# A change to a kernel

A Trainium2 kernel in raw Bass. Each change is traced through the code before it is run; then its result is given, and at the end why.

## The inputs

From the reference program:

~~~python
kernel_name = 'mk_seq_preln_d1_jaxref_r4_c3c013'
~~~

The reference program's inputs, by name, type and shape:

~~~text
L0_attn_x: float32 [4, 2048, 512]
L0_attn_time_maa_k: float32 [1, 1, 512]
L0_attn_time_maa_v: float32 [1, 1, 512]
L0_attn_time_maa_r: float32 [1, 1, 512]
L0_attn_time_maa_g: float32 [1, 1, 512]
L0_attn_time_decay: float32 [32, 1]
L0_attn_time_faaaa: float32 [32, 1]
L0_attn_Wr: float32 [512, 512]
L0_attn_Wk: float32 [512, 512]
L0_attn_Wv: float32 [512, 512]
L0_attn_Wg: float32 [512, 512]
L0_attn_Wo: float32 [512, 512]
L0_attn_gamma: float32 [512]
L0_attn_beta: float32 [512]
L0_ffn_W0: float32 [2048, 512]
L0_ffn_bias0: float32 [2048]
L0_ffn_W1: float32 [512, 2048]
L0_ffn_bias1: float32 [512]
~~~

## The kernel

This version passes the check below. Parts that the changes do not touch are left out, as marked.

~~~python
from contextlib import ExitStack
import numpy as np
import concourse.bass as bass
from concourse import mybir
F32, F16, I32 = mybir.dt.float32, mybir.dt.float16, mybir.dt.int32
ALU = mybir.AluOpType
ACT = mybir.ActivationFunctionType
AX = mybir.AxisListType
P = 128
C = 512
H, N = 32, 16
G = C // P
HID = 2048
Q = 64
BT, NT = 256, 2
NCH = BT // Q
T = 2048
NH = HID // P
UNITS = 16
RING = 5
LN_EPS = 1e-5
GN_EPS = 1e-5 * 144
KS = 2.0 ** 10
ATT_S = 2.0 ** -5
STATE_S = 2.0 ** -7
YG_S = 2.0 ** -1
EXP_BITS = 0x7F800000
RSQRT_MAGIC = 0x5F3759DF
def due(count):
    return not isinstance(count, int) or count > 0
RSQRT_STEPS = 11
def rsqrt_step(eng, k, done, at, x, y, t):
    if k > 0:
        eng.wait_ge(done, at + k)
    if k == 0:
        op = eng.tensor_scalar(t.bitcast(I32), x.bitcast(I32), 1, None, ALU.logical_shift_right)
    elif k == 1:
        op = eng.tensor_scalar(y.bitcast(I32), t.bitcast(I32), -1.0, float(RSQRT_MAGIC), ALU.mult, ALU.add)
    elif k % 3 == 2:
        op = eng.tensor_tensor(t, y, y, ALU.mult)
    elif k % 3 == 0:
        op = eng.scalar_tensor_tensor(out=t, in0=t, scalar=-0.5, in1=x, op0=ALU.mult, op1=ALU.mult)
# ... lines 43 to 257 stand in the diff
    return ap.rearrange("p (h d) -> p h d", h=H)
def program(nc, ctx, a, consts, x, out, wd, nb):
    def sb(name, shape, dt=F32, own=ctx):
        return own.enter_context(nc.sbuf_tensor(name, shape, dt))
    def ps(name, shape, dt=F32):
        return ctx.enter_context(nc.psum_tensor(name, shape, dt))
    def sem(name):
        return ctx.enter_context(nc.semaphore(name))
    maas = [a[f"L0_attn_time_maa_{m}"] for m in "krvg"]
    weights = [a[f"L0_attn_W{m}"] for m in "krvgo"]
    decay, bonus, gamma, beta = (a[f"L0_attn_{v}"] for v in ("time_decay", "time_faaaa", "gamma", "beta"))
    W0, W1 = a["L0_ffn_W0"], a["L0_ffn_W1"]
    def x_rows(x, n):
        return x[NT * n:NT * n + NT, :, :].rearrange("t p c -> p t c")
    ident = sb("ident", [P, P])
    ident16 = sb("ident16", [P, P], F16)
# ... lines 274 to 279 stand in the diff
    wb = sb("wb", [P, H])
    wk = sb("wk", [P, H])
    ws = sb("ws", [P, G])
    wsf = sb("wsf", [P, G])
    flag = sb("flag", [P, nb + 1])
    gam = sb("gam", [P, G])
    bet = sb("bet", [P, G])
    gn_eps = sb("gn_eps", [P, 1])
    half_rho_g = sb("half_rho_g", [P, 1])
    out_scale = sb("out_scale", [P, 1])
    b0 = sb("b0", [P, NH])
    b1 = sb("b1", [P, C])
    xa = sb("xa", [P, NT, C])
    bn = sb("bn", [P, NT, 6])
    mv = sb("mv", [P, NT, 2])
    ln_a, ln_r, ln_t, ln_n = (sb(f"ln_{c}", [P, NT]) for c in "artn")
    xnT = sb("xnT", [P, G, BT + 1])
    dx = sb("dx", [P, G, BT])
    mixf = sb("mixf", [P, 2, G, BT])
    mix = sb("mix", [P, 2, 2, G, BT], F16)
# ... lines 300 to 306 stand in the diff
    s_w = [sem(f"s_w{t}") for t in range(RING)]
    s_e0, s_n, s_x, s_t = (sem(f"s_{v}") for v in ("e0", "n", "x", "t"))
    s_bn, s_ln, s_xn, s_X, s_xT, s_carry, s_dx, s_mix, s_mh, s_ml = (
        sem(f"s_{v}") for v in ("bn", "ln", "xn", "X", "xT", "carry", "dx", "mix", "mh", "ml"))
    s_pK, s_pR, s_pG, s_pV, s_kh, s_kl, s_rh, s_rl = (
        sem(f"s_{v}") for v in ("pK", "pR", "pG", "pV", "kh", "kl", "rh", "rl"))
    s_vh, s_vl, s_vw, s_vwh, s_vwl, s_kt, s_kN, s_tg, s_gT = (
        sem(f"s_{v}") for v in ("vh", "vl", "vw", "vwh", "vwl", "kt", "kN", "tg", "gT"))
    s_sc, s_am, s_ah, s_al, s_av, s_in, s_kv, s_km, s_S, s_wsf, s_Sh, s_Sl, s_Sw, s_yi, s_y = (
        sem(f"s_{v}") for v in ("sc", "am", "ah", "al", "av", "in", "kv", "km", "S", "wsf", "Sh", "Sl", "Sw", "yi", "y"))
    s_sq, s_gs, s_gn, s_yn, s_yT, s_af, s_yg, s_ygh, s_ygl, s_Wo, s_x1, s_zero = (
        sem(f"s_{v}") for v in ("sq", "gs", "gn", "yn", "yT", "af", "yg", "ygh", "ygl", "Wo", "x1", "zero"))
    s_fbn, s_fln, s_xh, s_fT, s_fx, s_up, s_h, s_dn, s_e, s_o, s_frho = (
        sem(f"s_{v}") for v in ("fbn", "fln", "xh", "fT", "fx", "up", "h", "dn", "e", "o", "frho"))
    LN_STEPS = 2 * NT + 2 + RSQRT_STEPS
    LN_PER, GN_PER = 2 + RSQRT_STEPS, 1 + RSQRT_STEPS
    def dve_ln(eng, n, k):
        if k < NT:
            if k == 0:
                eng.wait_ge(s_xa, 16 * (n + 1))
            eng.bn_stats(bn[:, k, :], xa[:, k, :]).then_inc(s_bn, 1)
        elif k < 2 * NT:
            t = k - NT
            eng.wait_ge(s_bn, 2 * NT * n + t + 1)
            eng.bn_aggr(mv[:, t, :], bn[:, t, :]).then_inc(s_bn, 1)
        elif k == 2 * NT:
            eng.wait_ge(s_bn, 2 * NT * (n + 1))
            eng.tensor_scalar(ln_a[:, :], mv[:, :, 1], LN_EPS, None, ALU.add).then_inc(s_ln, 1)
        elif k <= 2 * NT + RSQRT_STEPS:
            at = LN_PER * n + 1
            if k == 2 * NT + 1:
                eng.wait_ge(s_ln, at)
            rsqrt_step(eng, k - 2 * NT - 1, s_ln, at, ln_a[:, :], ln_r[:, :], ln_t[:, :])
# ... lines 340 to 347 left out
    def dve_mix(eng, n, m, g):
        if g == 0:
            if m == 0:
                eng.wait_ge(s_dx, n + 1)
            before = 4 * n + m - 1
            if due(before):
                eng.wait_ge(s_ml, before)
        last = eng.scalar_tensor_tensor(out=mixf[:, m % 2, g, :], in0=dx[:, g, :], scalar=maa[:, m, g:g + 1],
                                        in1=xnT[:, g, 1:BT + 1], op0=ALU.mult, op1=ALU.add)
        if g == G - 1:
            last.then_inc(s_mix, 1)
    def act_norm(eng, n):
        eng.wait_ge(s_ln, LN_PER * (n + 1))
        for t in range(NT):
            eng.activation(xa[:, t, :], xa[:, t, :], ACT.Identity, bias=ln_n[:, t:t + 1],
                           scale=ln_r[:, t:t + 1]).then_inc(s_xn, 1)
    def act_xT(eng, n):
        if due(n):
            eng.wait_ge(s_dx, n)
            eng.wait_ge(s_mix, 4 * n)
        eng.wait_ge(s_carry, n + 1)
        for t in range(NT):
            eng.wait_ge(s_X, NT * n + t + 1)
            src = T32 if t else B[:, :]
            eng.activation(xnT[:, :, 1 + P * t:1 + P * t + P], src.rearrange("p (g t) -> p g t", g=G),
                           ACT.Copy).then_inc(s_xT, 1)
    def act_mix_hi(eng, n, m):
        eng.wait_ge(s_mix, 4 * n + m + 1)
        if m >= 2:
            eng.wait_ge((s_pK, s_pR)[m - 2], 2 * n + 2)
        elif due(2 * n):
            eng.wait_ge((s_pV, s_pG)[m], 2 * n)
        eng.activation(mix[:, m % 2, 0, :, :], mixf[:, m % 2, :, :], ACT.Copy).then_inc(s_mh, 1)
    def pool_mix_lo(eng, n, m):
        eng.wait_ge(s_mh, 4 * n + m + 1)
        eng.tensor_tensor(mix[:, m % 2, 1, :, :], mixf[:, m % 2, :, :], mix[:, m % 2, 0, :, :],
                          ALU.subtract).then_inc(s_ml, 1)
    def pe_X(eng, n, t):
        eng.wait_ge(s_xn, NT * n + t + 1)
        dst = T32 if t else B
# ... lines 388 to 418 stand in the diff
                eng.wait_ge(s_maa, 64)
                dve_dx(eng, 0)
# ... lines 421 to 539 stand in the diff
    rx = sb("rx", [P, 4, G, BT], F16)
    vbd = sb("vbd", [P, NT, 2, 2, 2, C // 2], F16)
    kN = sb("kN", [P, NT, 2, C], F16)
    vN = sb("vN", [P, NT, 2, 2, C // 2], F16)
    vw32 = sb("vw32", [P, C])
    vw = sb("vw", [P, NT, 2, C], F16)
    gT = sb("gT", [P, G, BT])
    att32 = sb("att32", [P, 2, C])
    att = sb("att", [P, 2, 2, 2 * C], F16)
# ... lines 549 to 551 left out
    Shl = sb("Shl", [P, 2, 2, C], F16)
# ... lines 553 to 555 left out
    gn_s, gn_a, gn_r, gn_t = (sb(f"gn_{c}", [P, NT, H]) for c in "sart")
    ygT = sb("ygT", [P, G, BT])
    yg = sb("yg", [P, 2, G, BT], F16)
# ... lines 559 to 562 left out
    xh = sb("xh", [P, NT, C], F16)
    xT = sb("xT", [P, G, BT], F16)
    hT = sb("hT", [P, NH, BT], F16)
    e16 = sb("e16", [P, NT, C], F16)
    sc = ps("sc", [P, 2, C])
    Y = ps("Y", [P, 2, C])
    F = ps("F", [P, 2, C])
    def in_step(n):
        return n < nb, 1 <= n <= nb, 2 <= n <= nb + 1, n + 1 < nb, 3 <= n <= nb + 2
    def pe_project_T(eng, out, w, n, m, half):
        for gg in range(2):
            g = 2 * half + gg
            for i, (a, b) in enumerate(PASSES):
                for kk in range(G):
                    mm = eng.matmul(out[:, gg * BT:(gg + 1) * BT], WT[:, w, a, kk, rows(g)],
# ... lines 578 to 619 left out
        for hl in range(2):
# ... lines 621 to 834 left out
    def dve_lo(eng, projected, dst, half):
        g2 = slice(2 * half, 2 * half + 2)
        return eng.scalar_tensor_tensor(out=dst[:, 1, g2, :], in0=projected.rearrange("p (g t) -> p g t", g=2),
                                        scalar=1.0 / KS, in1=dst[:, 0, g2, :], op0=ALU.mult, op1=ALU.subtract)
# ... lines 839 to 871 left out
        eng.scalar_tensor_tensor(out=x1[:, n % 2, t, :], in0=B[:, :], scalar=out_scale[:, 0:1],
                                 in1=x1[:, n % 2, t, :], op0=ALU.mult, op1=ALU.add).then_inc(s_x1, 1)
# ... lines 874 to 904 left out
        dst = kv[:, :].rearrange("p (g c) -> p g c", g=G)
        src = (Y[:, 1, :] if c % 2 else T32).rearrange("p (g c) -> p g c", g=G)
# ... lines 907 to 920 left out
        eng.scalar_tensor_tensor(out=gT[:, g2, :], in0=gT[:, g2, :], scalar=1.0,
                                 in1=B[:, :].rearrange("p (g t) -> p g t", g=2),
                                 op0=ALU.add, op1=ALU.mult).then_inc(s_gT, 1)
# ... lines 924 to 943 left out
        at = LN_PER * f + 1
# ... lines 945 to 948 left out
        eng.scalar_tensor_tensor(out=fl_n[:, :], in0=f_mv[:, :, 0], scalar=-1.0, in1=fl_r[:, :],
                                 op0=ALU.mult, op1=ALU.mult).then_inc(s_fln, 1)
# ... lines 951 to 1248 left out
    def sp_step(eng, n):
# ... lines 1250 to 1265 left out
        if late:
            eng.wait_ge(s_o, NT * (n - 2))
            eng.dma_start(x_rows(out, n - 3), x1[:, (n - 3) % 2, :, :]).then_inc(s_st, 16)
# ... lines 1269 to 1274 left out
        if tail:
            p = n - 1
            if due(p - 1):
                eng.wait_ge(s_st, 16 * (p - 1))
# ... lines 1279 to 1281 left out
        if n + 2 < nb:
            eng.wait_ge(s_X, NT * (n + 2))
            eng.dma_start(xa[:, :, :], x_rows(x, n + 2)).then_inc(s_xa, 16)
        if ff:
            for i in range(8, 16):
                sp_weights(eng, use + i)
    steps = range(nb + 3)
    with nc.Block() as block:
        @block.sync
# ... lines 1291 to 1296 stand in the diff
            for n in steps:
                sp_step(eng, n)
            eng.wait_ge(s_st, 16 * nb)
        @block.tensor
        def _(eng):
            eng.wait_ge(s_zero, 2)
            for n in steps:
                pe_step(eng, n)
        @block.vector
        def _(eng):
            eng.tensor_scalar(f_rho[:, :], f_rho[:, :], 1.0 / KS, None, ALU.mult).then_inc(s_frho, 1)
            eng.wait_ge(s_frho, 1)
            for n in steps:
                dve_step(eng, n)
        @block.scalar
        def _(eng):
            eng.wait_ge(s_frho, 1)
            for n in steps:
                act_step(eng, n)
        @block.gpsimd
        def _(eng):
            eng.memset(Sw[:, :], 0.0).then_inc(s_zero, 1)
            eng.memset(Shl[:, 0, :, :].rearrange("p a c -> p (a c)").bitcast(F32), 0.0).then_inc(s_zero, 1)
            for t in (kx, rx):
                eng.memset(t[:, :, :, :].rearrange("p q g t -> p (q g t)").bitcast(F32), 0.0)
            eng.memset(vbd[:, :, :, :, :, :].rearrange("p t c a b d -> p (t c a b d)").bitcast(F32), 0.0).then_inc(s_zero, 1)
            for n in steps:
                pool_step(eng, n)
def build(nc, a, consts, wd, out):
    tiles = lambda v: v.rearrange("b (t p) c -> (b t) p c", p=P)
    ntok = a["L0_attn_x"].shape[0] * a["L0_attn_x"].shape[1]
# ... lines 1328 to 1332 left out
def constants():
# ... lines 1334 to 1336 left out
    spread = 32 * (r % 4) + N * (r // Q) + r % Q // 4
# ... lines 1338 to 1347 left out
def kernel(**inputs):
# ... lines 1349 to 1351 left out
    arrays, aps, consts = {}, {}, {}
    for name in _INS:
        v = np.ascontiguousarray(inputs[name])
        arrays[f"in_{name}"] = v
        aps[name] = nc.dram_tensor(f"in_{name}", v.shape, mybir.dt.from_np(v.dtype), kind="ExternalInput").ap()
    for name, v in constants().items():
        v = np.ascontiguousarray(v)
        arrays[f"const_{name}"] = v
        consts[name] = nc.dram_tensor(f"const_{name}", v.shape, mybir.dt.from_np(v.dtype), kind="ExternalInput").ap()
    shape = inputs["L0_attn_x"].shape
    wd = nc.dram_tensor("w_dram", (UNITS, P, 4 * C), F16, kind="Internal").ap()
# ... lines 1363 to 1366 left out
~~~

## The check

Each version is built for the chip and then run in the instruction-level simulator with its race detector on. The run must end, and the outputs must be finite and agree with the reference within bounds. A version can fail by a data race, a semaphore race, a deadlock, NaN or inf, wrong values, a read of memory that it has not written, or a refusal by the build. The simulator fills memory that was never written with NaN and refuses most reads of bytes that still belong to an earlier tile.

## Change 1, to the kernel above

~~~diff
--- before.py
+++ after.py
@@ -43,215 +43,10 @@
     else:
         op = eng.scalar_tensor_tensor(out=y, in0=t, scalar=1.5, in1=y, op0=ALU.add, op1=ALU.mult)
     op.then_inc(done, 1)
-class WeightUnits:
-    def __init__(self, nc, ctx, tag, sources, slots, rounds, shares, centre=None, spread=()):
-        nu = len(sources)
-        self.sources, self.rounds, self.centre, self.nr = sources, rounds, centre, len(slots)
-        self.spread, self.full = spread, [16 * 8 if u in spread else 16 for u in range(nu)]
-        self.raw = [slots[u % len(slots)] for u in range(nu)]
-        self.junk = ctx.enter_context(nc.sbuf_tensor(f"{tag}junk", [P, C], F32))
-        self.bn = ctx.enter_context(nc.sbuf_tensor(f"{tag}bn", [P, nu, G, 6], F32))
-        self.mv = ctx.enter_context(nc.sbuf_tensor(f"{tag}mv", [P, nu, G, 2], F32))
-        self.sums = ctx.enter_context(nc.sbuf_tensor(f"{tag}sums", [P, nu, G], F32))
-        self.landed = [ctx.enter_context(nc.semaphore(f"{tag}landed{u}")) for u in range(nu)]
-        self.s_cent = ctx.enter_context(nc.semaphore(f"{tag}cent"))
-        self.s_sum = ctx.enter_context(nc.semaphore(f"{tag}sum"))
-        self.s_bn = ctx.enter_context(nc.semaphore(f"{tag}bns"))
-        self.nbn = 0
-        self.dve_units = [[u for u in r if u != centre][-share:] for r, share in zip(rounds, shares)]
-        self.act_units = [[u for u in r if u not in d and u != centre] + [u for u in r if u == centre]
-                          for r, d in zip(rounds, self.dve_units)]
-        self.act_order = [u for a in self.act_units for u in a]
-    def load(self, eng, u):
-        if u not in self.spread:
-            eng.dma_start(self.raw[u], self.sources[u].rearrange("(b p) c -> p b c", p=P)).then_inc(self.landed[u], 16)
-            return
-        rows = self.sources[u].rearrange("(b q h d) c -> h q d b c", b=G, h=2, d=N)
-        for h in range(2):
-            for q in range(4):
-                eng.dma_start(self.raw[u][Q * h + q:Q * h + Q:4], rows[h, q]).then_inc(self.landed[u], 16)
-    def act_squares(self, eng, k):
-        for u in self.act_units[k]:
-            eng.wait_ge(self.landed[u], self.full[u])
-            if u == self.centre:
-                eng.wait_ge(self.s_cent, 1)
-            for b in range(G):
-                before = self.act_order.index(u) * G + b
-                if due(before):
-                    eng.wait_ge(self.s_sum, before)
-                eng.activation(self.junk[:, :], self.raw[u][:, b, :], ACT.Square,
-                               accum_out=self.sums[:, u, b:b + 1]).then_inc(self.s_sum, 1)
-    def dve_squares(self, eng, k):
-        bn, mv, sums, units = self.bn, self.mv, self.sums, self.dve_units[k]
-        for u in units:
-            eng.wait_ge(self.landed[u], self.full[u])
-        for u in units:
-            for b in range(G):
-                eng.bn_stats(bn[:, u, b, :], self.raw[u][:, b, :]).then_inc(self.s_bn, 1)
-                self.nbn += 1
-        eng.wait_ge(self.s_bn, self.nbn)
-        for u in units:
-            for b in range(G):
-                eng.bn_aggr(mv[:, u, b, :], bn[:, u, b, :]).then_inc(self.s_bn, 1)
-                self.nbn += 1
-        eng.wait_ge(self.s_bn, self.nbn)
-        for u in units:
-            eng.tensor_tensor(sums[:, u, :], mv[:, u, :, 0], mv[:, u, :, 0], ALU.mult).then_inc(self.s_bn, 1)
-            self.nbn += 1
-        eng.wait_ge(self.s_bn, self.nbn)
-        for u in units:
-            eng.tensor_tensor(sums[:, u, :], sums[:, u, :], mv[:, u, :, 1], ALU.add).then_inc(self.s_bn, 1)
-            self.nbn += 1
-        eng.wait_ge(self.s_bn, self.nbn)
-        for u in units:
-            eng.tensor_scalar(sums[:, u, :], sums[:, u, :], float(C), None, ALU.mult).then_inc(self.s_bn, 1)
-            self.nbn += 1
-        eng.wait_ge(self.s_bn, self.nbn)
-    def wait_act_sum(self, eng, u):
-        if u in self.act_order:
-            eng.wait_ge(self.s_sum, self.act_order.index(u) * G + G)
-def load_weights(nc, tag, wu, cols, place, rho, scl, ident16, centring, load_first, load_last, s_const,
-                 begun=0, aside=None, stash=None, stashed=None, finish=None):
-    nu, nr, rounds, raw, landed, centre = len(cols), wu.nr, wu.rounds, wu.raw, wu.landed, wu.centre
-    with ExitStack() as own:
-        nat = own.enter_context(nc.sbuf_tensor(f"{tag}nat", [P, 2, 2, G, C], F16))
-        most = own.enter_context(nc.sbuf_tensor(f"{tag}most", [P, rho.shape[1]], F32))
-        tps = own.enter_context(nc.psum_tensor(f"{tag}tps", [P, 4, 2 * C], F16))
-        cps = tps[:, :, :].bitcast(F32)
-        s_cen = own.enter_context(nc.semaphore(f"{tag}cen"))
-        s_max = own.enter_context(nc.semaphore(f"{tag}max"))
-        s_all = own.enter_context(nc.semaphore(f"{tag}all"))
-        s_norm = own.enter_context(nc.semaphore(f"{tag}norm"))
-        s_scl = own.enter_context(nc.semaphore(f"{tag}scl"))
-        s_hi = own.enter_context(nc.semaphore(f"{tag}hi"))
-        s_lo = own.enter_context(nc.semaphore(f"{tag}lo"))
-        s_tr = own.enter_context(nc.semaphore(f"{tag}tr"))
-        s_evd = own.enter_context(nc.semaphore(f"{tag}evd"))
-        s_eva = own.enter_context(nc.semaphore(f"{tag}eva"))
-        def other(k, engine, eng):
-            if aside and aside[0] == k and engine in aside[1]:
-                aside[1][engine](eng)
-        def cspan(k):
-            cs = [cols[u] for u in rounds[k]]
-            return slice(min(cs), max(cs) + 1)
-        def evacuate(eng, u, hl, evacuated):
-            for half in range(2):
-                if due(4 * u + 2 * hl + half + 1): eng.wait_ge(s_tr, 4 * u + 2 * hl + half + 1)
-                out = place(u, hl, half)
-                src = tps[:, 2 * hl + half, :].rearrange("p (k b i) -> p k b i", k=2, b=G)
-                if hl:
-                    eng.activation(out, src, ACT.Copy).then_inc(evacuated, 1)
-                else:
-                    eng.tensor_copy(out, src).then_inc(evacuated, 1)
-        with nc.Block() as block:
-            @block.sync
-            def _(eng):
-                load_first(eng)
-                for u in sorted(range(begun, nu), key=lambda u: u != centre):
-                    if u >= nr:
-                        if due(u - nr + 1): eng.wait_ge(s_lo, u - nr + 1)
-                    wu.load(eng, u)
-                load_last(eng)
-                if stash:
-                    for u in range(nu):
-                        eng.wait_ge(s_evd, 2 * u + 2)
-                        eng.wait_ge(s_eva, 2 * u + 2)
-                        stash(eng, u)
-                    eng.wait_ge(stashed, 16 * nu)
-            @block.scalar
-            def _(eng):
-                other(0, "scalar", eng)
-                if not begun:
-                    wu.act_squares(eng, 0)
-                for k, units_k in enumerate(rounds):
-                    if due(k + 1): eng.wait_ge(s_all, k + 1)
-                    eng.activation(rho[:, cspan(k)], most[:, cspan(k)], ACT.Sqrt).then_inc(s_norm, 1)
-                    for u in units_k:
-                        if due(4 * k + 4): eng.wait_ge(s_scl, 4 * k + 4)
-                        if due(4 * (u - 2) + 4): eng.wait_ge(s_tr, 4 * (u - 2) + 4)
-                        eng.activation(nat[:, u % 2, 0, :, :], raw[u], ACT.Identity,
-                                                 scale=scl[:, cols[u]:cols[u] + 1]).then_inc(s_hi, 1)
-                        if u != units_k[0]:
-                            evacuate(eng, u - 1, 1, s_eva)
-                    evacuate(eng, units_k[-1], 1, s_eva)
-                    if k + 1 < len(rounds):
-                        other(k + 1, "scalar", eng)
-                        wu.act_squares(eng, k + 1)
-                if finish:
-                    finish["scalar"](eng)
-            @block.gpsimd
-            def _(eng):
-                other(0, "gpsimd", eng)
-                for k in range(len(rounds)):
-                    if due(cspan(k).stop): eng.wait_ge(s_max, cspan(k).stop)
-                    eng.partition_all_reduce(most[:, cspan(k)], most[:, cspan(k)], P,
-                                                        bass.bass_isa.ReduceOp.max).then_inc(s_all, 1)
-            @block.vector
-            def _(eng):
-                other(0, "vector", eng)
-                if centre is not None:
-                    eng.wait_ge(s_cen, 1)
-                    eng.tensor_copy(raw[centre], cps).then_inc(wu.s_cent, 1)
-                if not begun:
-                    wu.dve_squares(eng, 0)
-                for k, units_k in enumerate(rounds):
-                    for w in range(cspan(k).start, cspan(k).stop):
-                        us = [u for u in units_k if cols[u] == w]
-                        for u in us:
-                            wu.wait_act_sum(eng, u)
-                        eng.tensor_reduce(most[:, w:w + 1], wu.sums[:, us[0]:us[-1] + 1, :], AX.XY, ALU.max).then_inc(s_max, 1)
-                    if due(k + 1): eng.wait_ge(s_norm, k + 1)
-                    rk, sk = rho[:, cspan(k)], scl[:, cspan(k)]
-                    eng.tensor_scalar(rk, rk, 1e-12, None, ALU.max).then_inc(s_scl, 1)
-                    if due(4 * k + 1): eng.wait_ge(s_scl, 4 * k + 1)
-                    eng.tensor_scalar(rk.bitcast(I32), rk.bitcast(I32), EXP_BITS, None, ALU.bitwise_and).then_inc(s_scl, 1)
-                    if due(4 * k + 2): eng.wait_ge(s_scl, 4 * k + 2)
-                    eng.reciprocal(sk, rk).then_inc(s_scl, 1)
-                    if due(4 * k + 3): eng.wait_ge(s_scl, 4 * k + 3)
-                    eng.tensor_scalar(sk, sk, KS, None, ALU.mult).then_inc(s_scl, 1)
-                    if due(4 * k + 4): eng.wait_ge(s_scl, 4 * k + 4)
-                    for u in units_k:
-                        if u != units_k[0]:
-                            evacuate(eng, u - 1, 0, s_evd)
-                        if due(u + 1): eng.wait_ge(s_hi, u + 1)
-                        eng.scalar_tensor_tensor(
-                            out=nat[:, u % 2, 1, :, :].rearrange("p b c -> p (b c)"),
-                            in0=raw[u].rearrange("p b c -> p (b c)"),
-                            scalar=scl[:, cols[u]:cols[u] + 1],
-                            in1=nat[:, u % 2, 0, :, :].rearrange("p b c -> p (b c)"),
-                            op0=ALU.mult, op1=ALU.subtract).then_inc(s_lo, 1)
-                    evacuate(eng, units_k[-1], 0, s_evd)
-                    if k + 1 < len(rounds):
-                        other(k + 1, "vector", eng)
-                        wu.dve_squares(eng, k + 1)
-                if finish:
-                    finish["vector"](eng)
-            @block.tensor
-            def _(eng):
-                other(0, "tensor", eng)
-                eng.wait_ge(s_const, 32)
-                if centre is not None:
-                    eng.wait_ge(landed[centre], 16)
-                    for b in range(G):
-                        mm = eng.matmul(cps[:, b, :], centring, raw[centre][:, b, :], start=True, stop=True)
-                    mm.then_inc(s_cen, 1)
-                for u in range(nu):
-                    for k, units_k in enumerate(rounds):
-                        if k and u == units_k[0]:
-                            other(k, "tensor", eng)
-                    for hl in range(2):
-                        eng.wait_ge(s_lo if hl else s_hi, u + 1)
-                        for half in range(2):
-                            if due(u): eng.wait_ge(s_eva if hl else s_evd, 2 * (u - 1) + half + 1)
-                            for kk in range(2):
-                                for b in range(G):
-                                    k = 2 * half + kk
-                                    tr = eng.transpose(tps[:, 2 * hl + half, kk * C + b * P:kk * C + (b + 1) * P],
-                                                       nat[:, u % 2, hl, b, k * P:(k + 1) * P], ident16)
-                            tr.then_inc(s_tr, 1)
 PASSES = ((0, 0), (0, 1), (1, 0))
 STACK_PER = 16 * 3 * 4
 K_, R_, V_, G_, O_ = range(5)
+ATT_U, ALL_U, RAW_SLOTS, DONE_SLOTS = 5, 13, 11, 2
 def rows(t):
     return slice(P * t, P * t + P)
 def by_head(ap):
@@ -274,6 +69,7 @@
     WT = sb("WT", [P, 5, 2, G, C], F16)
     rho = sb("rho", [P, 5])
     f_rho = sb("f_rho", [P, 2])
+    ring = sb("ring", [P, RING, 2, 2 * C], F16)
     maa = sb("maa", [P, 4, G])
     wmask = sb("wmask", [P, NT * 8, Q])
     headmask = sb("headmask", [P, P])
@@ -300,7 +96,7 @@
     B = ps("B", [P, C])
     T16 = ps("T", [P, 2 * C], F16)
     T32 = T16[:, :].bitcast(F32)
-    s_ident, s_const, s_maa, s_tin, s_fin = (sem(f"s_{v}") for v in ("ident", "const", "maa", "tin", "fin"))
+    s_ident, s_const, s_maa, s_tin = (sem(f"s_{v}") for v in ("ident", "const", "maa", "tin"))
     s_xa, s_st, s_kx, s_rx, s_stash = (sem(f"s_{v}") for v in ("xa", "st", "kx", "rx", "stash"))
     s_xr = [sem(f"s_xr{t}") for t in range(2)]
     s_vbd = [sem(f"s_vbd{t}") for t in range(NT)]
@@ -388,31 +184,268 @@
         for g in range(G):
             tr = eng.transpose(dst[:, rows(g)], xa[:, t, rows(g)], ident[:, :])
         tr.then_inc(s_X, 1)
-    def attention_weights(early):
-        with ExitStack() as own:
-            raw = sb("raw", [P, 5, G, C], F32, own)
-            centring = sb("centring", [P, P], F32, own)
-            scl = sb("scl", [P, 5], F32, own)
-            wu = WeightUnits(nc, own, "a", weights, [raw[:, k, :, :] for k in range(5)], [[0, 1, 2, 3, 4]], [2], V_, (K_, R_))
-            def load_first(eng):
+    def prepare():
+        own = ctx.enter_context(ExitStack())
+        raw = sb("raw", [P, RAW_SLOTS, G, C], F32, own)
+        centring = sb("centring", [P, P], F32, own)
+        junk = sb("junk", [P, C], F32, own)
+        wbn = sb("wbn", [P, ALL_U, G, 6], F32, own)
+        wmv = sb("wmv", [P, ALL_U, G, 2], F32, own)
+        sums = sb("sums", [P, ALL_U, G], F32, own)
+        most = sb("most", [P, ATT_U + 2], F32, own)
+        scl = sb("scl", [P, ATT_U + 2], F32, own)
+        dist = sb("dist", [P, Q], F32, own)
+        after = sb("after", [P, Q], F32, own)
+        same = sb("same", [P, Q], F32, own)
+        ages = sb("ages", [P, 2], F32, own)
+        ep = sb("ep", [P, NT * 8], F32, own)
+        up = sb("up", [P, NT * 8], F32, own)
+        un = sb("un", [P, H], F32, own)
+        en = sb("en", [P, H], F32, own)
+        ec = sb("ec", [P, G], F32, own)
+        diag = sb("diag", [P, NT * 8, Q], F32, own)
+        tp = own.enter_context(nc.psum_tensor("tp", [P, 3, 2, C], F32))
+        landed = [own.enter_context(nc.semaphore(f"landed{u}")) for u in range(ALL_U)]
+        s_cen, s_cent, s_sum, s_wbn, s_max, s_all, s_norm, s_tr, s_hi, s_lo = (
+            own.enter_context(nc.semaphore(f"s_{v}")) for v in
+            ("cen", "cent", "sum", "wbn", "max", "all", "norm", "tr", "hi", "lo"))
+        s_scl = [own.enter_context(nc.semaphore(f"s_scl{k}")) for k in range(3)]
+        groups = (range(0, ATT_U), range(ATT_U, ATT_U + 4), range(ATT_U + 4, ALL_U))
+        places = (slice(0, ATT_U), slice(ATT_U, ATT_U + 1), slice(ATT_U + 1, ATT_U + 2))
+        rhos = (rho[:, :], f_rho[:, 0:1], f_rho[:, 1:2])
+        act_units = ((K_, R_, G_), (5, 6), (9, 10))
+        dve_units = ((V_, O_), (7, 8), (11, 12))
+        act_order = [u for us in act_units for u in us]
+        tables = [(dist[:, :], consts["dist"]), (after[:, :], consts["after"]), (same[:, :], consts["same"]),
+                  (ages[:, :], consts["ages"]), (headmask[:, :], consts["headmask"]),
+                  (en[:, :], decay.rearrange("h o -> (h o)").partition_broadcast(P)),
+                  (un[:, :], bonus.rearrange("h o -> (h o)").partition_broadcast(P)),
+                  (gam[:, :], gamma.rearrange("(g p) -> p g", p=P)),
+                  (bet[:, :], beta.rearrange("(g p) -> p g", p=P)),
+                  (b0[:, :], a["L0_ffn_bias0"].rearrange("(g p) -> p g", p=P)),
+                  (b1[:, :], a["L0_ffn_bias1"].partition_broadcast(P))]
+        for h in range(8):
+            tables.append((ec[Q * (h % 2) + h // 2:Q * (h % 2) + Q:4, :],
+                           decay.rearrange("(g h) o -> h (g o)", h=8)[h].partition_broadcast(N)))
+        def full(u):
+            return 16 * 8 if u in (K_, R_) else 16
+        def load(eng, u):
+            dst = raw[:, u % RAW_SLOTS, :, :]
+            if u < ATT_U:
+                source = weights[u]
+            elif u < ATT_U + 4:
+                source = W0[C * (u - ATT_U):C * (u - ATT_U) + C, :]
+            else:
+                source = W1[:, C * (u - ATT_U - 4):C * (u - ATT_U - 4) + C]
+            if u not in (K_, R_):
+                eng.dma_start(dst, source.rearrange("(b p) c -> p b c", p=P)).then_inc(landed[u], 16)
+                return
+            parts = source.rearrange("(b q h d) c -> h q d b c", b=G, h=2, d=N)
+            for h in range(2):
+                for q in range(4):
+                    eng.dma_start(dst[Q * h + q:Q * h + Q:4], parts[h, q]).then_inc(landed[u], 16)
+        def group(u):
+            return 0 if u < ATT_U else (u - ATT_U) // 4 + 1
+        def column(u):
+            k = places[group(u)].start + (u if u < ATT_U else 0)
+            return slice(k, k + 1)
+        def split(u, half, hl):
+            two = slice(2 * half, 2 * half + 2)
+            if u < ATT_U:
+                return WT[:, u, hl, two, :]
+            slot = (u - ATT_U) % DONE_SLOTS
+            return ring[:, 2 * slot + half, :, hl * C:(hl + 1) * C]
+        def act_squares(eng, k):
+            for u in act_units[k]:
+                eng.wait_ge(landed[u], full(u))
+                for b in range(G):
+                    before = act_order.index(u) * G + b
+                    if due(before):
+                        eng.wait_ge(s_sum, before)
+                    eng.activation(junk[:, :], raw[:, u % RAW_SLOTS, b, :], ACT.Square,
+                                   accum_out=sums[:, u, b:b + 1]).then_inc(s_sum, 1)
+        def act_hi(eng, k):
+            eng.wait_ge(s_scl[k], 4)
+            for u in groups[k]:
+                if u - ATT_U >= DONE_SLOTS:
+                    eng.wait_ge(s_stash, 16 * (u - ATT_U - DONE_SLOTS + 1))
+                for half in range(2):
+                    eng.wait_ge(s_tr, 2 * u + half + 1)
+                    eng.activation(split(u, half, 0), tp[:, (2 * u + half) % 3, :, :], ACT.Identity,
+                                   scale=scl[:, column(u)]).then_inc(s_hi, 1)
+        def dve_lo(eng, k):
+            for u in groups[k]:
+                for half in range(2):
+                    eng.wait_ge(s_hi, 2 * u + half + 1)
+                    eng.scalar_tensor_tensor(out=split(u, half, 1), in0=tp[:, (2 * u + half) % 3, :, :],
+                                             scalar=scl[:, column(u)], in1=split(u, half, 0), op0=ALU.mult,
+                                             op1=ALU.subtract).then_inc(s_lo, 1)
+        def dve_squares(eng, k):
+            us, n = dve_units[k], 22 * k
+            for u in us:
+                eng.wait_ge(landed[u], full(u))
+                for b in range(G):
+                    eng.bn_stats(wbn[:, u, b, :], raw[:, u % RAW_SLOTS, b, :]).then_inc(s_wbn, 1)
+            eng.wait_ge(s_wbn, n + 8)
+            for u in us:
+                for b in range(G):
+                    eng.bn_aggr(wmv[:, u, b, :], wbn[:, u, b, :]).then_inc(s_wbn, 1)
+            eng.wait_ge(s_wbn, n + 16)
+            for u in us:
+                eng.tensor_tensor(sums[:, u, :], wmv[:, u, :, 0], wmv[:, u, :, 0], ALU.mult).then_inc(s_wbn, 1)
+            eng.wait_ge(s_wbn, n + 18)
+            for u in us:
+                eng.tensor_tensor(sums[:, u, :], sums[:, u, :], wmv[:, u, :, 1], ALU.add).then_inc(s_wbn, 1)
+            eng.wait_ge(s_wbn, n + 20)
+            for u in us:
+                eng.tensor_scalar(sums[:, u, :], sums[:, u, :], float(C), None, ALU.mult).then_inc(s_wbn, 1)
+            eng.wait_ge(s_wbn, n + 22)
+        def dve_scale(eng, k):
+            eng.wait_ge(s_sum, G * (act_order.index(act_units[k][-1]) + 1))
+            if k == 0:
+                for u in groups[0]:
+                    eng.tensor_reduce(most[:, u:u + 1], sums[:, u, :], AX.X, ALU.max).then_inc(s_max, 1)
+            else:
+                us = groups[k]
+                eng.tensor_reduce(most[:, places[k]], sums[:, us[0]:us[-1] + 1, :], AX.XY, ALU.max).then_inc(s_max, 1)
+            eng.wait_ge(s_norm, k + 1)
+            rk, sk = rhos[k], scl[:, places[k]]
+            eng.tensor_scalar(rk, rk, 1e-12, None, ALU.max).then_inc(s_scl[k], 1)
+            eng.wait_ge(s_scl[k], 1)
+            eng.tensor_scalar(rk.bitcast(I32), rk.bitcast(I32), EXP_BITS, None, ALU.bitwise_and).then_inc(s_scl[k], 1)
+            eng.wait_ge(s_scl[k], 2)
+            eng.reciprocal(sk, rk).then_inc(s_scl[k], 1)
+            eng.wait_ge(s_scl[k], 3)
+            eng.tensor_scalar(sk, sk, KS, None, ALU.mult).then_inc(s_scl[k], 1)
+            eng.wait_ge(s_scl[k], 4)
+        def act_sqrt(eng, k):
+            eng.wait_ge(s_all, k + 1)
+            eng.activation(rhos[k], most[:, places[k]], ACT.Sqrt).then_inc(s_norm, 1)
+        def act_exps(eng):
+            eng.wait_ge(s_n, 6)
+            for q in range(NT * 8):
+                eng.activation(wmask[:, q, :], dist[:, :], ACT.Exp, scale=ep[:, q:q + 1]).then_inc(s_x, 1)
+            eng.activation(wb[:, :], wb[:, :], ACT.Exp).then_inc(s_x, 1)
+            eng.activation(wk[:, :], wk[:, :], ACT.Exp).then_inc(s_x, 1)
+            eng.activation(ws[:, :], ec[:, :], ACT.Exp, scale=-float(Q)).then_inc(s_x, 1)
+        nq = NT * 8
+        def dve_exponents(eng):
+            eng.wait_ge(s_tin, 16 * len(tables))
+            eng.wait_ge(s_e0, 2)
+            eng.tensor_scalar(wb[:, :], en[:, :], ages[:, 0:1], None, ALU.mult).then_inc(s_n, 1)
+            eng.tensor_scalar(wk[:, :], en[:, :], ages[:, 1:2], None, ALU.mult).then_inc(s_n, 1)
+            for p in range(2):
+                half = slice(Q * p, Q * p + Q)
+                eng.tensor_scalar(ep[half, :], en[half, p:H:2], -1.0, None, ALU.mult).then_inc(s_n, 1)
+                eng.tensor_copy(up[half, :], un[half, p:H:2]).then_inc(s_n, 1)
+            eng.wait_ge(s_n, 6)
+            eng.tensor_tensor(diag[:, :, :], same[:, :].unsqueeze(1).to_broadcast([P, nq, Q]),
+                              up[:, :].unsqueeze(2).to_broadcast([P, nq, Q]), ALU.mult).then_inc(s_n, 1)
+        def dve_tables(eng):
+            eng.wait_ge(s_x, nq + 3)
+            eng.tensor_tensor(wmask[:, :, :], wmask[:, :, :],
+                              after[:, :].unsqueeze(1).to_broadcast([P, nq, Q]), ALU.mult).then_inc(s_t, 1)
+            eng.wait_ge(s_t, 1)
+            eng.wait_ge(s_n, 7)
+            eng.tensor_tensor(wmask[:, :, :], wmask[:, :, :], diag[:, :, :], ALU.add).then_inc(s_t, 1)
+            eng.tensor_scalar(wb[:, :], wb[:, :], ATT_S / STATE_S, None, ALU.mult).then_inc(s_t, 1)
+            eng.tensor_scalar(wk[:, :], wk[:, :], STATE_S / KS, None, ALU.mult).then_inc(s_t, 1)
+            eng.tensor_scalar(gam[:, :], gam[:, :], YG_S / (2 * KS), None, ALU.mult).then_inc(s_t, 1)
+            eng.tensor_scalar(bet[:, :], bet[:, :], YG_S / (2 * KS), None, ALU.mult).then_inc(s_t, 1)
+            eng.memset(flag[:, :], 1.0).then_inc(s_t, 1)
+            eng.wait_ge(s_t, 7)
+            eng.memset(flag[:, 0:nb + 1:T // BT], 0.0).then_inc(s_t, 1)
+            eng.tensor_tensor(gn_eps[:, :], rho[:, K_:K_ + 1], rho[:, R_:R_ + 1], ALU.mult).then_inc(s_t, 1)
+            eng.wait_ge(s_t, 9)
+            eng.tensor_tensor(gn_eps[:, :], gn_eps[:, :], rho[:, V_:V_ + 1], ALU.mult).then_inc(s_t, 1)
+            eng.wait_ge(s_t, 10)
+            eng.reciprocal(gn_eps[:, :], gn_eps[:, :]).then_inc(s_t, 1)
+            eng.wait_ge(s_t, 11)
+            eng.tensor_tensor(gn_eps[:, :], gn_eps[:, :], gn_eps[:, :], ALU.mult).then_inc(s_t, 1)
+            eng.wait_ge(s_t, 12)
+            eng.tensor_scalar(gn_eps[:, :], gn_eps[:, :], GN_EPS * ATT_S ** 2, None, ALU.mult).then_inc(s_t, 1)
+            eng.tensor_scalar(half_rho_g[:, :], rho[:, G_:G_ + 1], 0.5 / KS, None, ALU.mult).then_inc(s_t, 1)
+            eng.tensor_tensor(out_scale[:, :], rho[:, G_:G_ + 1], rho[:, O_:O_ + 1], ALU.mult).then_inc(s_t, 1)
+            eng.wait_ge(s_t, 15)
+            eng.tensor_scalar(out_scale[:, :], out_scale[:, :], 1.0 / (KS * YG_S), None, ALU.mult).then_inc(s_t, 1)
+            eng.wait_ge(s_t, 16)
+        with nc.Block() as block:
+            @block.sync
+            def _(eng):
                 eng.dma_start(xa[:, :, :], x_rows(x, 0)).then_inc(s_xa, 16)
                 eng.dma_start(ident[:, :], consts["ident"]).then_inc(s_ident, 16)
+                load(eng, V_)
                 eng.dma_start(centring[:, :], consts["centring"]).then_inc(s_const, 16)
                 eng.dma_start(ident16[:, :], consts["ident16"]).then_inc(s_const, 16)
                 for m, v in enumerate(maas):
                     eng.dma_start(maa[:, m, :], v.rearrange("a b (g p) -> p (a b g)", p=P),
                                   allow_slow_non_contiguous=True).then_inc(s_maa, 16)
-            def load_last(eng):
-                for u in early.rounds[0]:
-                    early.load(eng, u)
-                eng.dma_start(b0[:, :], a["L0_ffn_bias0"].rearrange("(g p) -> p g", p=P),
-                              allow_slow_non_contiguous=True).then_inc(s_fin, 16)
-                eng.dma_start(b1[:, :], a["L0_ffn_bias1"].partition_broadcast(P)).then_inc(s_fin, 16)
-            def pe_start(eng):
+                for u in (K_, R_, G_, O_, 5, 6, 7, 8):
+                    load(eng, u)
+                for dst, src in tables:
+                    eng.dma_start(dst, src, allow_slow_non_contiguous=True).then_inc(s_tin, 16)
+                for u in (9, 10):
+                    load(eng, u)
+                for u in (11, 12):
+                    eng.wait_ge(s_lo, 2 * (u - RAW_SLOTS) + 2)
+                    load(eng, u)
+                for u in range(ATT_U, ALL_U):
+                    eng.wait_ge(s_lo, 2 * u + 2)
+                    q = 2 * ((u - ATT_U) % DONE_SLOTS)
+                    eng.dma_start(wd[2 * (u - ATT_U):2 * (u - ATT_U) + 2].rearrange("q p e -> p q e"),
+                                  ring[:, q:q + 2, :, :].rearrange("p q k e -> p q (k e)")).then_inc(s_stash, 16)
+            @block.tensor
+            def _(eng):
                 eng.wait_ge(s_ident, 16)
                 for t in range(NT):
                     pe_X(eng, 0, t)
-            def dve_start(eng):
+                eng.wait_ge(s_const, 32)
+                eng.wait_ge(landed[V_], full(V_))
+                for b in range(G):
+                    mm = eng.matmul(tp[:, b // 2, b % 2, :], centring[:, :], raw[:, V_, b, :], start=True, stop=True)
+                mm.then_inc(s_cen, 1)
+                eng.wait_ge(s_cent, 1)
+                for u in range(ALL_U):
+                    eng.wait_ge(landed[u], full(u))
+                    for half in range(2):
+                        at = 2 * u + half
+                        if at >= 3:
+                            eng.wait_ge(s_lo, at - 2)
+                        for i in range(2):
+                            for j in range(G):
+                                b, k = (2 * half + i, j) if group(u) == 1 else (j, 2 * half + i)
+                                tr = eng.transpose(tp[:, at % 3, i, rows(j)], raw[:, u % RAW_SLOTS, b, rows(k)],
+                                                   ident[:, :])
+                        tr.then_inc(s_tr, 1)
+            @block.scalar
+            def _(eng):
+                act_norm(eng, 0)
+                act_xT(eng, 0)
+                for m in range(2):
+                    act_mix_hi(eng, 0, m)
+                act_squares(eng, 0)
+                eng.wait_ge(s_tin, 16 * len(tables))
+                for t in (en, ec):
+                    eng.activation(t[:, :], t[:, :], ACT.Exp).then_inc(s_e0, 1)
+                act_sqrt(eng, 0)
+                act_hi(eng, 0)
+                act_exps(eng)
+                act_squares(eng, 1)
+                act_sqrt(eng, 1)
+                act_hi(eng, 1)
+                act_squares(eng, 2)
+                act_sqrt(eng, 2)
+                act_hi(eng, 2)
+            @block.gpsimd
+            def _(eng):
+                for m in range(2):
+                    pool_mix_lo(eng, 0, m)
+                for k in range(3):
+                    eng.wait_ge(s_max, ATT_U + k)
+                    eng.partition_all_reduce(most[:, places[k]], most[:, places[k]], P,
+                                             bass.bass_isa.ReduceOp.max).then_inc(s_all, 1)
+            @block.vector
+            def _(eng):
                 for k in range(LN_STEPS):
                     dve_ln(eng, 0, k)
                 eng.memset(xnT[:, :, 0:1], 0.0).then_inc(s_carry, 1)
@@ -421,119 +454,22 @@
                 for m in range(2):
                     for g in range(G):
                         dve_mix(eng, 0, m, g)
-            def act_start(eng):
-                act_norm(eng, 0)
-                act_xT(eng, 0)
-                for m in range(2):
-                    act_mix_hi(eng, 0, m)
-            def pool_start(eng):
-                for m in range(2):
-                    pool_mix_lo(eng, 0, m)
-            def place(u, hl, half):
-                return WT[:, u, hl, 2 * half:2 * half + 2, :].rearrange("p k (b i) -> p k b i", b=G)
-            load_weights(nc, "a", wu, range(5), place, rho[:, :], scl[:, :], ident16[:, :], centring[:, :],
-                         load_first, load_last, s_const,
-                         aside=(0, dict(vector=dve_start, scalar=act_start, tensor=pe_start, gpsimd=pool_start)),
-                         finish=dict(vector=lambda eng: early.dve_squares(eng, 0),
-                                     scalar=lambda eng: early.act_squares(eng, 0)))
-    def feed_forward_weights(wu):
-        with ExitStack() as own:
-            dist = sb("dist", [P, Q], F32, own)
-            after = sb("after", [P, Q], F32, own)
-            same = sb("same", [P, Q], F32, own)
-            ages = sb("ages", [P, 2], F32, own)
-            ep = sb("ep", [P, NT * 8], F32, own)
-            up = sb("up", [P, NT * 8], F32, own)
-            un = sb("un", [P, H], F32, own)
-            en = sb("en", [P, H], F32, own)
-            ec = sb("ec", [P, G], F32, own)
-            diag = sb("diag", [P, NT * 8, Q], F32, own)
-            scl = sb("f_scl", [P, 2], F32, own)
-            done = sb("done", [P, 2 * UNITS, 2 * C], F16, own)
-            loads = [(dist[:, :], consts["dist"]), (after[:, :], consts["after"]), (same[:, :], consts["same"]),
-                     (ages[:, :], consts["ages"]), (headmask[:, :], consts["headmask"]),
-                     (en[:, :], decay.rearrange("h o -> (h o)").partition_broadcast(P)),
-                     (un[:, :], bonus.rearrange("h o -> (h o)").partition_broadcast(P)),
-                     (gam[:, :], gamma.rearrange("(g p) -> p g", p=P)),
-                     (bet[:, :], beta.rearrange("(g p) -> p g", p=P))]
-            for h in range(8):
-                loads.append((ec[Q * (h % 2) + h // 2:Q * (h % 2) + Q:4, :],
-                              decay.rearrange("(g h) o -> h (g o)", h=8)[h].partition_broadcast(N)))
-            def load_first(eng):
-                for dst, src in loads:
-                    eng.dma_start(dst, src, allow_slow_non_contiguous=True).then_inc(s_tin, 16)
-            def load_last(eng):
-                eng.wait_ge(s_fin, 32)
-            def act_tables(eng):
-                eng.wait_ge(s_tin, 16 * len(loads))
-                for t in (en, ec):
-                    eng.activation(t[:, :], t[:, :], ACT.Exp).then_inc(s_e0, 1)
-                eng.wait_ge(s_n, 6)
-                for q in range(NT * 8):
-                    eng.activation(wmask[:, q, :], dist[:, :], ACT.Exp, scale=ep[:, q:q + 1]).then_inc(s_x, 1)
-                eng.activation(wb[:, :], wb[:, :], ACT.Exp).then_inc(s_x, 1)
-                eng.activation(wk[:, :], wk[:, :], ACT.Exp).then_inc(s_x, 1)
-                eng.activation(ws[:, :], ec[:, :], ACT.Exp, scale=-float(Q)).then_inc(s_x, 1)
-            def dve_tables(eng):
-                nq = NT * 8
-                eng.wait_ge(s_tin, 16 * len(loads))
-                eng.wait_ge(s_e0, 2)
-                eng.tensor_scalar(wb[:, :], en[:, :], ages[:, 0:1], None, ALU.mult).then_inc(s_n, 1)
-                eng.tensor_scalar(wk[:, :], en[:, :], ages[:, 1:2], None, ALU.mult).then_inc(s_n, 1)
-                for p in range(2):
-                    half = slice(Q * p, Q * p + Q)
-                    eng.tensor_scalar(ep[half, :], en[half, p:H:2], -1.0, None, ALU.mult).then_inc(s_n, 1)
-                    eng.tensor_copy(up[half, :], un[half, p:H:2]).then_inc(s_n, 1)
-                eng.wait_ge(s_n, 6)
-                eng.tensor_tensor(diag[:, :, :], same[:, :].unsqueeze(1).to_broadcast([P, nq, Q]),
-                                  up[:, :].unsqueeze(2).to_broadcast([P, nq, Q]), ALU.mult).then_inc(s_n, 1)
-                eng.wait_ge(s_x, nq + 3)
-                eng.tensor_tensor(wmask[:, :, :], wmask[:, :, :],
-                                  after[:, :].unsqueeze(1).to_broadcast([P, nq, Q]), ALU.mult).then_inc(s_t, 1)
-                eng.wait_ge(s_t, 1)
-                eng.wait_ge(s_n, 7)
-                eng.tensor_tensor(wmask[:, :, :], wmask[:, :, :], diag[:, :, :], ALU.add).then_inc(s_t, 1)
-                eng.tensor_scalar(wb[:, :], wb[:, :], ATT_S / STATE_S, None, ALU.mult).then_inc(s_t, 1)
-                eng.tensor_scalar(wk[:, :], wk[:, :], STATE_S / KS, None, ALU.mult).then_inc(s_t, 1)
-                eng.tensor_scalar(gam[:, :], gam[:, :], YG_S / (2 * KS), None, ALU.mult).then_inc(s_t, 1)
-                eng.tensor_scalar(bet[:, :], bet[:, :], YG_S / (2 * KS), None, ALU.mult).then_inc(s_t, 1)
-                eng.memset(flag[:, :], 1.0).then_inc(s_t, 1)
-                eng.wait_ge(s_t, 7)
-                eng.memset(flag[:, 0:nb + 1:T // BT], 0.0).then_inc(s_t, 1)
-                eng.tensor_tensor(gn_eps[:, :], rho[:, K_:K_ + 1], rho[:, R_:R_ + 1], ALU.mult).then_inc(s_t, 1)
-                eng.wait_ge(s_t, 9)
-                eng.tensor_tensor(gn_eps[:, :], gn_eps[:, :], rho[:, V_:V_ + 1], ALU.mult).then_inc(s_t, 1)
-                eng.wait_ge(s_t, 10)
-                eng.reciprocal(gn_eps[:, :], gn_eps[:, :]).then_inc(s_t, 1)
-                eng.wait_ge(s_t, 11)
-                eng.tensor_tensor(gn_eps[:, :], gn_eps[:, :], gn_eps[:, :], ALU.mult).then_inc(s_t, 1)
-                eng.wait_ge(s_t, 12)
-                eng.tensor_scalar(gn_eps[:, :], gn_eps[:, :], GN_EPS * ATT_S ** 2, None, ALU.mult).then_inc(s_t, 1)
-                eng.tensor_scalar(half_rho_g[:, :], rho[:, G_:G_ + 1], 0.5 / KS, None, ALU.mult).then_inc(s_t, 1)
-                eng.tensor_tensor(out_scale[:, :], rho[:, G_:G_ + 1], rho[:, O_:O_ + 1], ALU.mult).then_inc(s_t, 1)
-                eng.wait_ge(s_t, 15)
-                eng.tensor_scalar(out_scale[:, :], out_scale[:, :], 1.0 / (KS * YG_S), None, ALU.mult).then_inc(s_t, 1)
-                eng.wait_ge(s_t, 16)
-            def place(u, hl, half):
-                if u < 4:
-                    tiles = done[:, 4 * u:4 * u + 4, hl * C:(hl + 1) * C].rearrange("p b (k i) -> p k b i", k=G)
-                    return tiles[:, 2 * half:2 * half + 2]
-                k = 4 * u + 2 * half
-                return done[:, k:k + 2, hl * C:(hl + 1) * C].rearrange("p k (b i) -> p k b i", b=G)
-            def stash(eng, u):
-                eng.dma_start(wd[2 * u:2 * u + 2].rearrange("q p e -> p q e"),
-                              done[:, 4 * u:4 * u + 4, :].rearrange("p (q k) e -> p q (k e)", q=2)).then_inc(s_stash, 16)
-            load_weights(nc, "f", wu, [u // 4 for u in range(8)], place, f_rho[:, :], scl[:, :], ident16[:, :], None,
-                         load_first, load_last, s_const, len(wu.rounds[0]),
-                         aside=(0, dict(vector=dve_tables, scalar=act_tables)), stash=stash, stashed=s_stash)
-    with ExitStack() as own:
-        f_raw = sb("f_raw", [P, 4, G, C], F32, own)
-        sources = [W0[C * u:C * u + C, :] for u in range(4)] + [W1[:, C * u:C * u + C] for u in range(4)]
-        wu = WeightUnits(nc, own, "f", sources, [f_raw[:, k, :, :] for k in range(4)], [[0, 1, 2, 3], [4, 5, 6, 7]],
-                         [1, 2])
-        attention_weights(wu)
-        feed_forward_weights(wu)
-    ring = sb("ring", [P, RING, 2, 2 * C], F16)
+                eng.wait_ge(s_cen, 1)
+                eng.tensor_copy(raw[:, V_, :, :], tp[:, 0:2, :, :].rearrange("p a b c -> p (a b) c")).then_inc(s_cent, 1)
+                eng.wait_ge(s_cent, 1)
+                dve_squares(eng, 0)
+                dve_scale(eng, 0)
+                dve_exponents(eng)
+                dve_lo(eng, 0)
+                dve_squares(eng, 1)
+                dve_scale(eng, 1)
+                dve_tables(eng)
+                dve_lo(eng, 1)
+                dve_squares(eng, 2)
+                dve_scale(eng, 2)
+                dve_lo(eng, 2)
+        own.close()
+    prepare()
     kT = sb("kT", [P, 2, G, BT], F16)
     rT = sb("rT", [P, 2, G, BT], F16)
     kx = sb("kx", [P, 4, G, BT], F16)
@@ -1291,6 +1227,7 @@
         def _(eng):
             eng.wait_ge(s_X, NT)
             eng.dma_start(xa[:, :, :], x_rows(x, 1)).then_inc(s_xa, 16)
+            eng.wait_ge(s_stash, 16 * 8)
             for i in range(RING):
                 sp_weights(eng, i)
             eng.wait_ge(s_zero, 3)
~~~

### Trace

1. Hunks in order.
 - Hunk 1 deletes `WeightUnits` and `load_weights` and adds `ATT_U, ALL_U, RAW_SLOTS, DONE_SLOTS = 5, 13, 11, 2`.
 - Hunk 2 allocates `ring` [P,5,2,2C] F16 earlier.
 - Hunk 3 drops `s_fin`.
 - Hunk 4 replaces `attention_weights` with `prepare`: an 11-slot `raw`, a 6-bank PSUM `tp`, `landed[u]`, shared `s_hi`, `s_lo`, `s_tr`, `s_sum`, `s_wbn`, and `s_scl[k]`. `ring` slots stage the stash, counted on `s_stash`.
 - Hunk 5 ends the vector stream, removes `feed_forward_weights` and calls `prepare()`.
 - Hunk 6 adds `eng.wait_ge(s_stash, 16 * 8)` before the first `sp_weights`.

2. Space. PSUM: `tp` is 3*2*512*4 = 12 KiB, six banks; `B` and `T16` take one each, eight in all. `own.close()` precedes `sc`, `Y`, `F`, which take six again. SBUF: `raw` is 11*8192 = 90112 B, and the other `own` tensors add roughly 9.5 KB. The printed persistent tensors (WT 40960, ring 20480, mixf and mix 16384, xnT, dx, xa about 12300, wmask 4096, b1 2048 and small ones) make about 99 KB. The sum is near 198 KB, against about 208 KiB (212992 B) usable. Some 14 KB remain, so no refusal for space is visible.

3. Centring. PE waits `landed[V_]` and `s_const` 32, then writes `tp[:, b // 2, b % 2, :]`, four banks. DVE waits `s_cen` 1, copies into `raw[:, V_]`, and raises `s_cent`. PE's transposes wait `s_cent` 1, and DVE waits the same before its squares. `act_units` has no V_, so ACT never reads the raw V.

4. Could `tp` be overwritten early? `at = 2u+half`, slot `at % 3`. At 3 PE waits `s_lo` 1, so half 0 has been consumed; at 25, `s_lo` 23, meaning halves 0..22, and slot 25%3 = 1 was last used by 22. ACT reads after `s_tr`, DVE reads after `s_hi` of the same half. Two engines therefore never share a slot's banks.

5. Layout. For W0, `b, k = 2*half+i, j` puts row block 2*half+i into `ring[:, 2*slot+half, i]`; the old `done[4u+b]` grouped by two gives the same pair (q = b//2, k = b%2). W1 and the attention weights use b=j, k=2*half+i, as the old `place` did. The hi and lo halves go to columns `hl*C`. Values agree.

6. `raw` reuse. u=11 enters slot 0 (K_) after `s_lo` 2; u=12 enters slot 1 (R_) after `s_lo` 4. Those counts follow PE's transposes of K_ and R_. ACT's squares of both are earlier, since `dve_scale(0)` waits `s_sum` 12 before scl exists. The slots are free.

7. Counts. `dve_squares` adds 8+8+2+2+2 = 22 per group, matching `n = 22 * k`. `s_sum` targets are 12, 20, 28, matching three, two and two ACT units of four. `s_max` reaches 5, 6, 7, matching `ATT_U + k`. `s_t` runs 1..16 as before. `len(tables)` is 11+8 = 19, now including b0 and b1, which replaces the `s_fin` wait.

8. Is there a cycle between ACT and DVE? ACT order: squares 0, exps of en/ec, sqrt 0, hi 0, act_exps. DVE order: squares 0, scale 0, exponents, lo 0. Scale 0 needs `s_norm` 1, which needs only `s_tin`, `s_max`, `s_all`. Exponents need `s_e0` 2, already given. `act_exps` needs `s_n` 6, before lo 0 in DVE order. `dve_tables` needs `s_x` 19, raised before `act_squares(1)`. SP finishes its raw loads before the stash loop, and u=11 and 12 need only `s_lo` 4. `act_hi` for u=7 needs the first stash, which SP issues at `s_lo` 12. No cycle.

9. The stash ring. SP does, for u = 5..12: `eng.wait_ge(s_lo, 2 * u + 2)`, then a DMA from `ring[:, q:q + 2]` with `.then_inc(s_stash, 16)`. ACT, before rewriting a slot, does `eng.wait_ge(s_stash, 16 * (u - ATT_U - DONE_SLOTS + 1))`. First trips: u=5 uses rows 0 and 1, its stash issued at `s_lo` 12. u=6 uses rows 2 and 3, its stash at `s_lo` 14. u=7 reuses rows 0 and 1 and ACT waits `s_stash` 16, meant as "stash of 5 finished reading".

10. Can the stash of 6 be in flight before the stash of 5 is complete? `act_hi` for u=6 has no stash wait (6-5 = 1 < 2), and `dve_lo` for u=6 waits only `s_hi`. So `s_lo` 14 can come while stash 5 still moves, and SP issues stash 6 with no wait on `s_stash`. Two DMAs then raise one semaphore while ACT waits for its partial total of 16. The Trainium skill's DMA page says exactly this: with two DMAs in flight on one semaphore, a wait can pass on the later one's engine completions, and it asks for one semaphore per in-flight slot. It also denies FIFO completion for one issuing engine.

11. Is there any other line that orders them? SP's only waits in the loop are on `s_lo`; no landing of stash 5 feeds `s_lo` 14. A middle trip repeats it: u=8 waits 32 while stash 7, issued at `s_lo` 16, may already be in flight beside stash 6. At u=12 the wait is 96, with stash 11 possibly in flight beside stash 10. The consequence is that ACT may overwrite ring rows a stash still reads, but the wait itself is already ambiguous.

12. Hunk 6 waits 16*8 = 128, the full total, so it is exact; it also protects `ring` and `wd` before `sp_weights`. In `prepare`, the other shared DMA counters, `s_tin`, `s_const`, `s_maa`, are waited only at full totals, and `landed[u]` is per unit.

13. Weighing. Layout, space, PSUM, counts and progress close. What remains is `s_stash`: intermediate waits on a counter raised by unordered DMAs, present on the first reuse at u=7. The ring overwrite is a data race behind it, and met only through that wait. The forecast is a semaphore race, with residual doubt over whether the detector treats DMAs of one queue as ordered.

Verdict before the run: it fails with a semaphore race (chance of passing: 17 in 100).

### Result

The version failed with a semaphore race.

~~~text
SemaphoreRace: Activation (I-504) waits for semaphore $108 s_stash >= 16, which can be met by SP (I-109) (incremented it to 16) and also by SP (I-111) (incremented it to 32): on hardware the wait may pass after either.
~~~

## Trying a fix

Step 10 found this fault: I-109 is the stash of u=5 and I-111 that of u=6, and the Activation wait at u=7 can count either. SP must hold each stash until the earlier ones have landed; one line there makes every partial total exact.

~~~diff
--- before.py
+++ after.py
@@ -392,4 +392,6 @@
                 for u in range(ATT_U, ALL_U):
                     eng.wait_ge(s_lo, 2 * u + 2)
+                    if due(u - ATT_U):
+                        eng.wait_ge(s_stash, 16 * (u - ATT_U))
                     q = 2 * ((u - ATT_U) % DONE_SLOTS)
                     eng.dma_start(wd[2 * (u - ATT_U):2 * (u - ATT_U) + 2].rearrange("q p e -> p q e"),
~~~

Stash 6 now follows `s_stash` 16, stash 7 follows 32, and so on, so no increment can arrive before those that an Activation wait counts. The totals stay at 16 per unit and 128 in all. The new waits depend only on DMAs already issued, so they add no cycle, and no space is taken. What remains is a second fault behind the first, in the tables or the second block; the printed counts and slot reuses close. Chance of passing: 86 in 100.

The patched version passed the check.

The pass confirms that holding each stash back until the earlier ones have landed closes the race, and that no second fault showed in this check; the patched version was not run on a chip. It adds more order than needed: stashes from the two different slots, such as those of u=5 and u=6, can no longer overlap. Holding every stash is not the only cure, as the "must" above suggests: a counter per staging slot, raised at the stash `dma_start` and used in the waits of ACT and SP, would also order each reuse and would keep that overlap.

## Why change 1 failed

The deciding rule is in the DMA page of the Trainium skill: two DMAs in flight on one semaphore can fill each other's count. An increment that a wait does not count is safe when it is ordered after that wait, or after the increments that the wait counted; the stash of u=6 was ordered after neither.

Before the change `done` had rows for every unit, so no stash row was reused, and SP waited only for the full total, `eng.wait_ge(stashed, 16 * nu)`.

A chip would be exposed as well: ACT could overwrite ring rows that the first stash still reads, leaving wrong weights in `wd`; not run.

The trace in hindsight. The forecast was right. Step 10 decided it, by asking whether stash 6 can be in flight before stash 5 completes; step 9 gave the counts 12, 14 and 16. Step 2's space total rested on printed tensors and an estimate; the build reached the race check, so space is settled. The closing doubt, whether the detector treats DMAs of one queue as ordered, is settled by the message for the case at hand: it does not take the increments of these two stashes, both issued by SP, as ordered. Step 13's ring overwrite is the consequence of the same wait; in the patched version that wait passes only once the stash it guards against has landed.

To carry over. When several DMAs raise one semaphore, check for each wait for a partial total whether every DMA that it does not count is ordered after that wait, or after the increments that it counts. Where one is ordered after neither, give it a separate semaphore, or hold it until the counted ones have landed.
